# Raw Bass kernel for a gated cross-attention block with query-axis softmax, followed by a top-1 mixture-of-experts block

A Trainium2 kernel in raw Bass, reviewed for correctness before it was run.

## The reference

~~~python
import numpy as np
import jax
import jax.numpy as jnp
def _softmax(x, axis=-1):
    return jax.nn.softmax(x, axis=axis)
def _gelu(x):
    return jax.nn.gelu(x, approximate=True)
def _silu(x):
    return jax.nn.silu(x)
def _sigmoid(x):
    return jax.nn.sigmoid(x)
def _layernorm(x, axis=-1, eps=1e-05):
    m = jnp.mean(x, axis=axis, keepdims=True)
    v = jnp.var(x, axis=axis, keepdims=True)
    return (x - m) / jnp.sqrt(v + eps)
def _scatter_add(tgt, idx, src, axis=0):
    return tgt.at[idx].add(src)
def _segment_sum(src, seg, n):
    return jax.ops.segment_sum(src, seg, n)
kernel_name = 'mk_flamingo_gated_d1_seqx_r4_3d1d4a'
def setup_inputs(seed: int=0):
    np.random.seed(seed)
    _w = jnp.asarray
    def _rec_inputs():
        import jax
        import jax.numpy as jnp
        _rk = jax.random.key(seed)
        x = -0.0002928 + 1 * jax.random.normal(jax.random.fold_in(_rk, 1), (8, 512, 256), jnp.float32)
        _lenS = 512 - jax.random.randint(jax.random.fold_in(_rk, 7), (8,), 0, max(1, 512 // 4) + 1, jnp.int32)
        _lenS2 = 512 - jax.random.randint(jax.random.fold_in(_rk, 8), (8,), 0, max(1, 512 // 4) + 1, jnp.int32)
        _ctx_1024P = jax.random.normal(jax.random.fold_in(_rk, 11), (8, 16, 256), jnp.float32)
        _ctx_1024c = jax.random.dirichlet(jax.random.fold_in(_rk, 511), 0.3 * jnp.ones((16,), jnp.float32), (8, 512))
        _ctx_1024t = jnp.einsum('bsk,bkd->bsd', _ctx_1024c, _ctx_1024P)
        _ctx_1024t = _ctx_1024t * jax.lax.rsqrt(jnp.mean(jnp.square(_ctx_1024t)) + 1e-12) * 0.953939
        ctx_1024 = -1.39393e-06 + 0.999914 * (_ctx_1024t + 0.3 * jax.random.normal(jax.random.fold_in(_rk, 611), (8, 512, 256), jnp.float32))
        _g = jax.random.normal(jax.random.fold_in(_rk, 9001), (2, 1), jnp.float32)
        _g = jnp.sign(_g) * jnp.maximum(jnp.abs(_g), 1.0) + (_g == 0) * 1.0
        g_xattn = _g[0]
        g_ffn = _g[1]
        return (x, ctx_1024, g_xattn, g_ffn)
    x, ctx_1024, g_xattn, g_ffn = _rec_inputs()
    def _L0_xattn_setup():
        import jax, jax.numpy as jnp
        import numpy as np
        D_MODEL = 256
        N_HEAD = 16
        key = jax.random.key(seed)
        ks = jax.random.split(key, 12)
        B, T, D = (2, 512, D_MODEL)
        s = 1.0 / np.sqrt(D)
        return {'q': jax.random.normal(ks[0], (B, T, D), jnp.float32), 'k': jax.random.normal(ks[1], (B, T, D), jnp.float32), 'v': jax.random.normal(ks[2], (B, T, D), jnp.float32), 'w_q': jax.random.normal(ks[3], (D, D), jnp.float32) * s, 'b_q': jnp.zeros((D,), jnp.float32), 'w_k': jax.random.normal(ks[4], (D, D), jnp.float32) * s, 'b_k': jnp.zeros((D,), jnp.float32), 'w_v': jax.random.normal(ks[5], (D, D), jnp.float32) * s, 'b_v': jnp.zeros((D,), jnp.float32), 'w_o': jax.random.normal(ks[6], (D, D), jnp.float32) * s, 'b_o': jnp.zeros((D,), jnp.float32)}
    _L0_xattn_all = _L0_xattn_setup()
    _L0_xattn_in = {k: v for k, v in _L0_xattn_all.items() if k in ('w_q', 'b_q', 'w_k', 'b_k', 'w_v', 'b_v', 'w_o', 'b_o')}
    del _L0_xattn_all
    def _L0_ffn_setup():
        import jax, jax.numpy as jnp
        import numpy as np
        B, S, H, E = (2, 2048, 256, 8)
        SCALE = 0.5
        key = jax.random.key(seed)
        k1, k2 = jax.random.split(key)
        x = jax.random.normal(k1, (B, S, H), dtype=jnp.float32)
        gate_w = jax.random.normal(k2, (E, H), dtype=jnp.float32) * 0.02
        coeff = SCALE * (1.0 + 0.05 * jnp.arange(E, dtype=jnp.float32))
        expert_w = coeff[:, None, None] * jnp.eye(H, dtype=jnp.float32)
        return {'x': x, 'gate_w': gate_w, 'expert_w': expert_w}
    _L0_ffn_all = _L0_ffn_setup()
    _L0_ffn_in = {k: v for k, v in _L0_ffn_all.items() if k in ('gate_w', 'expert_w')}
    del _L0_ffn_all
    return {'x': x, 'ctx_1024': ctx_1024, 'g_xattn': g_xattn, 'g_ffn': g_ffn, 'L0_xattn_w_q': _L0_xattn_in['w_q'], 'L0_xattn_b_q': _L0_xattn_in['b_q'], 'L0_xattn_w_k': _L0_xattn_in['w_k'], 'L0_xattn_b_k': _L0_xattn_in['b_k'], 'L0_xattn_w_v': _L0_xattn_in['w_v'], 'L0_xattn_b_v': _L0_xattn_in['b_v'], 'L0_xattn_w_o': _L0_xattn_in['w_o'], 'L0_xattn_b_o': _L0_xattn_in['b_o'], 'L0_ffn_gate_w': _L0_ffn_in['gate_w'], 'L0_ffn_expert_w': _L0_ffn_in['expert_w']}
def reference(x, ctx_1024, g_xattn, g_ffn, L0_xattn_w_q, L0_xattn_b_q, L0_xattn_w_k, L0_xattn_b_k, L0_xattn_w_v, L0_xattn_b_v, L0_xattn_w_o, L0_xattn_b_o, L0_ffn_gate_w, L0_ffn_expert_w):
    import jax
    import jax.numpy as jnp
    def _L0_xattn_ref(q, k, v, w_q, b_q, w_k, b_k, w_v, b_v, w_o, b_o):
        import jax, jax.numpy as jnp
        import numpy as np
        D_MODEL = 256
        N_HEAD = 16
        B, T, D = q.shape
        H = N_HEAD
        nd = D // H
        qh = (q @ w_q + b_q).reshape(B, T, H, nd).transpose(0, 2, 1, 3)
        kh = (k @ w_k + b_k).reshape(B, T, H, nd).transpose(0, 2, 1, 3)
        vh = (v @ w_v + b_v).reshape(B, T, H, nd).transpose(0, 2, 1, 3)
        score = jnp.einsum('bhqd,bhkd->bhqk', qh, kh) / jnp.sqrt(jnp.float32(nd))
        causal = jnp.tril(jnp.ones((T, T), dtype=bool))
        score = jnp.where(causal, score, -jnp.inf)
        attn = jax.nn.softmax(score, axis=-2)
        out = jnp.einsum('bhqk,bhkd->bhqd', attn, vh)
        out = out.transpose(0, 2, 1, 3).reshape(B, T, D)
        return out @ w_o + b_o
    def _L0_ffn_ref(x, gate_w, expert_w):
        import jax, jax.numpy as jnp
        import numpy as np
        B, S, H, E = (2, 2048, 256, 8)
        SCALE = 0.5
        scores = jnp.einsum('bsh,eh->bse', x, gate_w)
        chosen = jnp.argmax(scores, axis=-1)
        onehot = jax.nn.one_hot(chosen, gate_w.shape[0], dtype=x.dtype)
        expert_out = jnp.einsum('bsh,efh->bsef', x, expert_w)
        return x + jnp.einsum('bsef,bse->bsf', expert_out, onehot)
    x = x + jnp.tanh(g_xattn[0]) * _L0_xattn_ref(_layernorm(x, axis=-1), ctx_1024, ctx_1024, L0_xattn_w_q, L0_xattn_b_q, L0_xattn_w_k, L0_xattn_b_k, L0_xattn_w_v, L0_xattn_b_v, L0_xattn_w_o, L0_xattn_b_o)
    x = x + jnp.tanh(g_ffn[0]) * _L0_ffn_ref(_layernorm(x, axis=-1), L0_ffn_gate_w, L0_ffn_expert_w)
    return x
_drawn_inputs = setup_inputs
def setup_inputs(seed=0):
    import zlib
    import numpy as np
    out = dict(_drawn_inputs(seed))
    spreads = {'L0_xattn_b_q': (0.0, 0.1),
     'L0_xattn_b_k': (0.0, 0.1),
     'L0_xattn_b_v': (0.0, 0.1),
     'L0_xattn_b_o': (0.0, 0.1)}
    factors = {}
    for name, (base, spread) in spreads.items():
        noise = np.random.default_rng([zlib.crc32(name.encode()), seed]).standard_normal(out[name].shape)
        drawn = base * np.exp(spread * noise) if base else spread * noise
        out[name] = jnp.asarray(drawn.astype(out[name].dtype))
    for name, factor in factors.items():
        out[name] = (out[name] * factor).astype(out[name].dtype)
    return out
~~~

## The kernel

A first version; none has passed the check yet.

The kernel runs eight batches through one software pipeline on five engines. While batch b's 64 score tiles go through matmul, max, exp and PV, batch b+1 is layer-normed, transposed, projected, split into hi and lo float32r parts and restacked through DRAM. Scores are held with keys on partitions, so the query-axis softmax becomes a free-axis reduction, and its normaliser is folded into V. A second loop over 32 row tiles applies layer norm, first-wins argmax routing and the selected expert, with every dependency carried by hand-placed semaphores.

~~~python
from contextlib import ExitStack
import concourse.bass as bass
from concourse import mybir
ALU = mybir.AluOpType
ACT = mybir.ActivationFunctionType
F32 = mybir.dt.float32
F32R = mybir.dt.float32r
BF16 = mybir.dt.bfloat16
AX_X = mybir.AxisListType.X
P = 128
EPS = 1e-5
NEG = -1e30
def attention_moe_kernel(nc, x, ctx, g_xattn, g_ffn, w_q, b_q, w_k, b_k, w_v, b_v, w_o, b_o,
                         gate_w, expert_w, out):
    B, T, D = x.shape
    E = gate_w.shape[0]
    HD = 16
    KD = D // P
    TT = T // P
    NT = B * TT
    PAIRS = P // (2 * HD)
    KB = 64
    NKB = T // KB
    TILES = KD * NKB * PAIRS
    BLOCKS = KD * NKB
    BANKS = 4
    RING = 4
    LAG = 3
    SCALE = HD ** -0.5
    WEIGHT_DMAS = 4 + 2 * KD + 2 + 1 + 2
    STACK_DMAS = 2 * 2 * 4
    assert SCALE == 0.25 and KD == 2 and NKB == 8 and TT == 4 and E == 8 and B >= 3
    PROJ = ("k", 0), ("k", 1), ("q", 0), ("q", 1)
    def queries(kb):
        return T - KB * kb
    def natural(v):
        return v.rearrange("p (kb i) -> p kb i", i=KB)
    def split_order(v, j):
        if PROJ[j][0] == "k":
            return v.rearrange("p (i kb) -> p kb i", kb=NKB)
        return natural(v)
    with ExitStack() as es:
        def sb(name, shape, dt=F32):
            return es.enter_context(nc.sbuf_tensor(name, shape, dt))
        def sem(name):
            return es.enter_context(nc.semaphore(name))
        x_all = sb("x_all", [P, NT, D])
        ctx_in = sb("ctx_in", [P, TT, D])
        xhat = sb("xhat", [P, TT, D])
        ctxT = sb("ctxT", [P, KD, T])
        xhatT = sb("xhatT", [P, KD, T])
        split = sb("split", [P, 4, 2, T], F32R)
        kstack = [sb(f"kstack{h}", [P, PAIRS, 2, T], F32R) for h in range(KD)]
        qstack = [sb(f"qstack{h}", [P, PAIRS, T], F32R) for h in range(KD)]
        v_rows = sb("v_rows", [P, 2, NKB, 2 * PAIRS, 2 * HD])
        v_scaled = sb("v_scaled", [P, RING, PAIRS, 2 * HD])
        probs = sb("probs", [P, RING, PAIRS, T])
        neg_max = sb("neg_max", [P, RING, PAIRS])
        z_sum = sb("z_sum", [P, RING, PAIRS])
        z_inv = sb("z_inv", [P, RING, PAIRS])
        attnT = sb("attnT", [P, KD, T])
        wq = sb("wq", [P, KD, D])
        wk = sb("wk", [P, KD, D])
        wv = sb("wv", [P, KD, D])
        wo = sb("wo", [P, KD, D])
        bq = sb("bq", [P, KD])
        bk = sb("bk", [P, KD])
        bv_all = sb("bv_all", [P, 2, D])
        bo_all = sb("bo_all", [P, D])
        gates_in = sb("gates_in", [P, 2])
        gates = sb("gates", [P, 2])
        identity = sb("identity", [P, P])
        identity_bf = sb("identity_bf", [P, P], BF16)
        causal_bf = sb("causal_bf", [P, KB], BF16)
        minus_half = sb("minus_half", [P, TT])
        stats = sb("stats", [P, TT, 6])
        mean_var = sb("mean_var", [P, TT, 2])
        var_eps = sb("var_eps", [P, TT])
        rstd = sb("rstd", [P, TT])
        gate_rows = sb("gate_rows", [E, D])
        gateT = sb("gateT", [P, KD, E])
        expert_rows = split[:].rearrange("p j h t -> p (j h t)").bitcast(F32).rearrange(
            "p (e d) -> p e d", d=D)
        expertT = sb("expertT", [P, KD, E, D])
        first_wins = sb("first_wins", [P, E])
        h_tile = sb("h_tile", [P, D])
        hT = sb("hT", [P, KD, P])
        acc = sb("acc", [P, D])
        best = sb("best", [P, 1])
        is_best = sb("is_best", [P, E])
        ranked = sb("ranked", [P, E])
        top_rank = sb("top_rank", [P, 1])
        onehot = sb("onehot", [P, E])
        scores_ps = es.enter_context(nc.psum_tensor("scores_ps", [P, BANKS, T], F32))
        attn_ps = es.enter_context(nc.psum_tensor("attn_ps", [P, KD, T], F32))
        misc_ps = es.enter_context(nc.psum_tensor("misc_ps", [P, 2, T], F32))
        split_dram = nc.dram_tensor("split_dram", [B, 4, 2, P, T], F32, kind="Internal").ap()
        weights_in = sem("weights_in")
        experts_in = sem("experts_in")
        tokens_in = sem("tokens_in")
        consts_zeroed = sem("consts_zeroed")
        consts_ready = sem("consts_ready")
        zeros_ready = sem("zeros_ready")
        gates_ready = sem("gates_ready")
        wq_scaled = sem("wq_scaled")
        wo_scaled = sem("wo_scaled")
        ln_stats = sem("ln_stats")
        ln_mean_var = sem("ln_mean_var")
        ln_var_eps = sem("ln_var_eps")
        ln_rstd = sem("ln_rstd")
        xhat_ready = sem("xhat_ready")
        resid_ready = sem("resid_ready")
        ctxT_filled = [sem(f"ctxT_filled{k}") for k in range(KD)]
        ctxT_copied = [sem(f"ctxT_copied{k}") for k in range(KD)]
        xhatT_filled = [sem(f"xhatT_filled{k}") for k in range(KD)]
        xhatT_copied = [sem(f"xhatT_copied{k}") for k in range(KD)]
        proj_filled = [sem(f"proj_filled_{a}{m}") for a, m in PROJ]
        proj_hi = [sem(f"proj_hi_{a}{m}") for a, m in PROJ]
        proj_lo = [sem(f"proj_lo_{a}{m}") for a, m in PROJ]
        split_stored = sem("split_stored")
        stack_loaded = [sem(f"stack_loaded{h}") for h in range(KD)]
        v_filled = [sem(f"v_filled{i}") for i in range(2)]
        v_copied = [sem(f"v_copied{i}") for i in range(2)]
        scores_done = sem("scores_done")
        max_done = sem("max_done")
        exp_done = sem("exp_done")
        zinv_done = sem("zinv_done")
        v_scaled_done = sem("v_scaled_done")
        pv_done = sem("pv_done")
        attn_copied = [sem(f"attn_copied{h}") for h in range(KD)]
        y_filled = [sem(f"y_filled{i}") for i in range(2)]
        y_added = [sem(f"y_added{i}") for i in range(2)]
        expertT_filled = sem("expertT_filled")
        expertT_copied = sem("expertT_copied")
        gateT_filled = sem("gateT_filled")
        gateT_copied = sem("gateT_copied")
        h_ready = sem("h_ready")
        hT_filled = sem("hT_filled")
        hT_copied = sem("hT_copied")
        logits_done = sem("logits_done")
        pick = sem("pick")
        experts_done = [sem(f"experts_done{c}") for c in range(4)]
        acc_step = sem("acc_step")
        row_ready = sem("row_ready")
        row_stored = sem("row_stored")
        x_t = x.rearrange("b (t p) d -> b p t d", p=P)
        ctx_t = ctx.rearrange("b (t p) d -> b p t d", p=P)
        out_t = out.rearrange("b (t p) d -> (b t) p d", p=P)
        block = es.enter_context(nc.Block())
        @block.sync
        def _(sp):
            def on_all(v):
                return v.rearrange("(a n) -> a n", a=1).partition_broadcast(P)
            def load_tokens(c):
                sp.dma_start(x_all[:, bass.ds(TT * c, TT), :],
                             x_t[bass.ds(c, 1)].rearrange("a p t d -> (a p) t d")).then_inc(tokens_in, 16)
                sp.dma_start(ctx_in[:], ctx_t[bass.ds(c, 1)].rearrange("a p t d -> (a p) t d"))\
                    .then_inc(tokens_in, 16)
            def store_split(c):
                for j in range(4):
                    sp.wait_ge(proj_lo[j], c + 1)
                    sp.wait_ge(proj_hi[j], c + 1)
                    sp.dma_start(split_dram[bass.ds(c, 1), j].rearrange("a h p t -> (a p) h t"),
                                 split[:, j].bitcast(F32)).then_inc(split_stored, 16)
            def load_stack(c, h):
                for a, stack in enumerate((kstack[h], qstack[h])):
                    for head in range(2):
                        for prod in range(4):
                            part = prod % 2 if a == 0 else prod // 2
                            src = split_dram[bass.ds(c, 1), 2 * a + h, part].rearrange(
                                "a (g s d) t -> s (a d) g t", s=2, d=HD)[head]
                            row = 64 * head + HD * prod
                            dst = stack[row:row + HD, :, head, :] if a == 0 else stack[row:row + HD, :, :]
                            sp.dma_start(dst.bitcast(F32), src).then_inc(stack_loaded[h], 16)
            load_tokens(0)
            for dst, w in ((wk, w_k), (wv, w_v), (wq, w_q), (wo, w_o)):
                sp.dma_start(dst[:], w.rearrange("(k p) n -> p k n", p=P)).then_inc(weights_in, 16)
            for dst, v in ((bq, b_q), (bk, b_k)):
                for k in range(KD):
                    sp.dma_start(dst[:, k:k + 1], v.rearrange("(k p a) -> k p a", p=P, a=1)[k])\
                        .then_inc(weights_in, 16)
            for i in range(2):
                sp.dma_start(bv_all[:, i, :], on_all(b_v)).then_inc(weights_in, 16)
            sp.dma_start(bo_all[:], on_all(b_o)).then_inc(weights_in, 16)
            for i, g in enumerate((g_xattn, g_ffn)):
                sp.dma_start(gates_in[:, i:i + 1], on_all(g)).then_inc(weights_in, 16)
            sp.dma_start(gate_rows[:], gate_w).then_inc(experts_in, 16)
            def iteration(b, first=False, last=False):
                if not last:
                    sp.wait_ge(ctxT_filled[0], b + 1)
                    sp.wait_ge(ctxT_filled[1], b + 1)
                    load_tokens(b + 1)
                if first:
                    store_split(b)
                    sp.wait_ge(split_stored, 64 * (b + 1))
                    load_stack(b, 0)
                else:
                    sp.wait_ge(scores_done, TILES * b)
                load_stack(b, 1)
                if not last:
                    store_split(b + 1)
                    sp.wait_ge(split_stored, 64 * (b + 2))
                    sp.wait_ge(scores_done, TILES * b + TILES // 2)
                    load_stack(b + 1, 0)
            iteration(0, first=True)
            with sp.Fori(1, B - 1) as b:
                iteration(b)
            sp.dma_start(expert_rows, expert_w.rearrange("e (k p) h -> p (e k) h", p=P))\
                .then_inc(experts_in, 16)
            iteration(B - 1, last=True)
            with sp.Fori(0, NT) as i:
                sp.wait_ge(row_ready, i + 1)
                sp.dma_start(out_t[bass.ds(i, 1)].rearrange("a p d -> (a p) d"),
                             x_all[:, bass.ds(i, 1), :].rearrange("p a d -> p (a d)"))\
                    .then_inc(row_stored, 16)
            sp.wait_ge(row_stored, 16 * NT)
        @block.gpsimd
        def _(pool):
            nc.gpsimd.memset(identity[:], 0.0)
            nc.gpsimd.memset(identity_bf[:], 0.0)
            nc.gpsimd.memset(causal_bf[:], 0.0)
            nc.gpsimd.memset(minus_half[:], -0.5).then_inc(consts_zeroed, 1)
            pool.wait_ge(consts_zeroed, 1)
            for m in (identity, identity_bf):
                nc.gpsimd.affine_select(out=m[:], in_=m[:], compare_op=ALU.not_equal, fill=1.0, base=0,
                                        pattern=[[-1, P]], channel_multiplier=1)
            for s in range(2):
                half = causal_bf[KB * s:KB * (s + 1), :]
                last = nc.gpsimd.affine_select(out=half, in_=half, compare_op=ALU.is_ge, fill=NEG, base=0,
                                               pattern=[[1, KB]], channel_multiplier=-1)
            last.then_inc(consts_ready, 1)
            def rstd_of(c):
                pool.wait_ge(ln_var_eps, c + 1)
                nc.gpsimd.tensor_tensor(rstd[:], var_eps[:], minus_half[:], ALU.pow).then_inc(ln_rstd, 1)
            def residual(c):
                pool.wait_ge(xhat_ready, c + 1)
                for t in range(TT):
                    row = x_all[:, bass.ds(TT * c + t, 1), :].rearrange("p a d -> p (a d)")
                    last = nc.gpsimd.tensor_tensor(row, row, bo_all[:], ALU.add)
                last.then_inc(resid_ready, 1)
            def scale_v(b, blk):
                if blk < 0:
                    b, blk = b - 1, blk + BLOCKS
                pool.wait_ge(zinv_done, BLOCKS * b + blk + 1)
                if isinstance(b, int) and BLOCKS * b + blk < RING:
                    pass
                else:
                    pool.wait_ge(pv_done, BLOCKS * b + blk - RING + 1)
                if blk == 0:
                    pool.wait_ge(v_copied[0], b + 1)
                    pool.wait_ge(v_copied[1], b + 1)
                h, kb = divmod(blk, NKB)
                slot = blk % RING
                rows = v_rows[:, bass.ds(b % 2, 1), kb, PAIRS * h:PAIRS * (h + 1), :]
                rows = rows.rearrange("p a g d -> p (a g) d")
                nc.gpsimd.tensor_tensor(v_scaled[:, slot], rows,
                                        z_inv[:, slot, :].unsqueeze(2).to_broadcast([P, PAIRS, 2 * HD]),
                                        ALU.mult).then_inc(v_scaled_done, 1)
            def iteration(b, first=False, last=False):
                for blk in range(BLOCKS):
                    if not (first and blk < 2):
                        scale_v(b, blk - 2)
                    if blk == 2 and not last:
                        rstd_of(b + 1)
                    if blk == 4 and not last:
                        residual(b + 1)
            pool.wait_ge(wo_scaled, 1)
            rstd_of(0)
            residual(0)
            iteration(0, first=True)
            with pool.Fori(1, B - 1) as b:
                iteration(b)
            iteration(B - 1, last=True)
            scale_v(B, -2)
            scale_v(B, -1)
            with pool.Fori(0, NT) as i:
                rstd_of(i + B)
        @block.tensor
        def _(pe):
            def transpose_ctx(c, k):
                if k == 0:
                    pe.wait_ge(tokens_in, 32 * (c + 1))
                if not (isinstance(c, int) and c == 0):
                    pe.wait_ge(v_copied[k], c)
                for t in range(TT):
                    last = nc.tensor.transpose(misc_ps[:, k, P * t:P * (t + 1)],
                                               ctx_in[:, t, P * k:P * (k + 1)], identity[:])
                last.then_inc(ctxT_filled[k], 1)
            def transpose_xhat(c, k, after_y):
                if k == 0:
                    pe.wait_ge(xhat_ready, c + 1)
                if after_y:
                    pe.wait_ge(y_added[k], c - 1)
                else:
                    pe.wait_ge(proj_lo[k], c + 1)
                for t in range(TT):
                    last = nc.tensor.transpose(misc_ps[:, k, P * t:P * (t + 1)],
                                               xhat[:, t, P * k:P * (k + 1)], identity[:])
                last.then_inc(xhatT_filled[k], 1)
            def project(c, j):
                a, m = PROJ[j]
                src, w = (ctxT, wk) if a == "k" else (xhatT, wq)
                for k in range(KD):
                    pe.wait_ge(ctxT_copied[k] if a == "k" else xhatT_copied[k], c + 1)
                for k in range(KD):
                    last = nc.tensor.matmul(misc_ps[:, m, :], w[:, k, P * m:P * (m + 1)], src[:, k, :],
                                            start=(k == 0), stop=(k == KD - 1))
                last.then_inc(proj_filled[j], 1)
            def project_v(c, i):
                pe.wait_ge(proj_lo[2 + i], c + 1)
                for t in range(2):
                    cols = slice(P * (2 * i + t), P * (2 * i + t + 1))
                    for k in range(KD):
                        last = nc.tensor.matmul(misc_ps[:, i, D * t:D * (t + 1)], ctxT[:, k, cols],
                                                wv[:, k, :], start=(k == 0), stop=(k == KD - 1))
                last.then_inc(v_filled[i], 1)
            def project_out(c, i, bank_free, count):
                pe.wait_ge(bank_free, count)
                for h in range(KD):
                    pe.wait_ge(attn_copied[h], c + 1)
                for t in range(2):
                    cols = slice(P * (2 * i + t), P * (2 * i + t + 1))
                    for h in range(KD):
                        last = nc.tensor.matmul(misc_ps[:, i, D * t:D * (t + 1)], attnT[:, h, cols],
                                                wo[:, h, :], start=(h == 0), stop=(h == KD - 1))
                last.then_inc(y_filled[i], 1)
            def keys_of(h, g, kb):
                return kstack[h][:, g].rearrange("p s (i kb) -> p (s i) kb", kb=NKB)[:, :, kb]
            def score(b, n, first):
                blk, g = divmod(n, PAIRS)
                h, kb = divmod(blk, NKB)
                L = queries(kb)
                if kb == 0 and g == 0:
                    pe.wait_ge(stack_loaded[h], 16 * STACK_DMAS * (b + 1))
                if not (first and n < BANKS):
                    pe.wait_ge(exp_done, TILES * b + n - BANKS + 1)
                s = scores_ps[:, n % BANKS, :]
                nc.tensor.matmul(s[:, 0:L], keys_of(h, g, kb),
                                 qstack[h][:, g, KB * kb:T], start=True, stop=False)
                nc.tensor.matmul(s[:, 0:KB], identity_bf[:], causal_bf[:], start=False, stop=True)\
                    .then_inc(scores_done, 1)
            def times_v(b, blk, first=False):
                if blk < 0:
                    b, blk = b - 1, blk + BLOCKS
                h, kb = divmod(blk, NKB)
                if kb == 0 and not first:
                    pe.wait_ge(attn_copied[h], b)
                pe.wait_ge(v_scaled_done, BLOCKS * b + blk + 1)
                slot = blk % RING
                for g in range(PAIRS):
                    last = nc.tensor.matmul(attn_ps[32 * g:32 * (g + 1), h, KB * kb:T],
                                            v_scaled[:, slot, g, :], probs[:, slot, g, 0:queries(kb)],
                                            start=(kb == 0), stop=(kb == NKB - 1))
                last.then_inc(pv_done, 1)
            def prepare(c, n, after_y=True):
                if n == 1:
                    transpose_ctx(c, 0)
                if n == 2:
                    transpose_ctx(c, 1)
                if n == 6:
                    project(c, 0)
                if n == 11:
                    project(c, 1)
                if n == 18:
                    transpose_xhat(c, 0, after_y)
                if n == 20:
                    transpose_xhat(c, 1, after_y)
                if n == 24:
                    project(c, 2)
                if n == 28:
                    project(c, 3)
                if n == 34:
                    project_v(c, 0)
                if n == 38:
                    project_v(c, 1)
            def iteration(b, first=False, last=False):
                for n in range(TILES):
                    score(b, n, first)
                    if n % PAIRS == 0 and not (first and n < LAG * PAIRS):
                        times_v(b, n // PAIRS - LAG, first)
                    if not first and n in (14, 16):
                        i = (n - 14) // 2
                        if last:
                            project_out(b - 1, i, v_copied[i], B)
                        else:
                            project_out(b - 1, i, proj_lo[i], b + 2)
                    if not last:
                        prepare(b + 1, n, after_y=not first)
            pe.wait_ge(consts_ready, 1)
            for n in range(TILES):
                if n == 6:
                    pe.wait_ge(weights_in, 16 * WEIGHT_DMAS)
                    pe.wait_ge(wq_scaled, 2)
                prepare(0, n, after_y=False)
            pe.wait_ge(zeros_ready, 1)
            iteration(0, first=True)
            with pe.Fori(1, B - 1) as b:
                iteration(b)
            iteration(B - 1, last=True)
            for blk in range(-LAG, 0):
                times_v(B, blk)
            for i in range(2):
                project_out(B - 1, i, y_added[i], B - 1)
            pe.wait_ge(experts_in, 32)
            for e in range(E):
                if e < BANKS:
                    pe.wait_ge(exp_done, B * TILES)
                else:
                    pe.wait_ge(expertT_copied, e - BANKS + 1)
                for k in range(KD):
                    for f in range(KD):
                        last = nc.tensor.transpose(
                            scores_ps[:, e % BANKS, D * k + P * f:D * k + P * (f + 1)],
                            expert_rows[:, KD * e + f, P * k:P * (k + 1)], identity[:])
                last.then_inc(expertT_filled, 1)
            pe.wait_ge(attn_copied[0], B)
            for k in range(KD):
                last = nc.tensor.transpose(attn_ps[:, 0, E * k:E * (k + 1)],
                                           gate_rows[:, P * k:P * (k + 1)], identity[0:E, 0:E])
            last.then_inc(gateT_filled, 1)
            pe.wait_ge(gateT_copied, 1)
            pe.wait_ge(expertT_copied, E)
            pe.wait_ge(y_added[0], B)
            pe.wait_ge(y_added[1], B)
            with pe.Fori(0, NT) as i:
                pe.wait_ge(h_ready, i + 1)
                for k in range(KD):
                    last = nc.tensor.transpose(misc_ps[:, 0, P * k:P * (k + 1)],
                                               h_tile[:, P * k:P * (k + 1)], identity[:])
                last.then_inc(hT_filled, 1)
                pe.wait_ge(hT_copied, i + 1)
                for k in range(KD):
                    last = nc.tensor.matmul(misc_ps[:, 1, 0:E], hT[:, k, :], gateT[:, k, :],
                                            start=(k == 0), stop=(k == KD - 1))
                last.then_inc(logits_done, 1)
                for c in range(4):
                    for k in range(KD):
                        last = nc.tensor.matmul(
                            scores_ps[:, c, :], hT[:, k, :],
                            expertT[:, k, 2 * c:2 * c + 2, :].rearrange("p e f -> p (e f)"),
                            start=(k == 0), stop=(k == KD - 1))
                    last.then_inc(experts_done[c], 1)
        @block.scalar
        def _(act):
            act.wait_ge(weights_in, 16 * WEIGHT_DMAS)
            nc.scalar.activation(gates[:], gates_in[:], ACT.Tanh).then_inc(gates_ready, 1)
            nc.scalar.mul(wq[:], wq[:], SCALE).then_inc(wq_scaled, 1)
            nc.scalar.mul(bq[:], bq[:], SCALE).then_inc(wq_scaled, 1)
            act.wait_ge(wq_scaled, 2)
            def copy(dst, src, filled, count, copied):
                act.wait_ge(filled, count)
                nc.scalar.copy(dst, src).then_inc(copied, 1)
            def split_hi(c, j):
                a, m = PROJ[j]
                act.wait_ge(proj_filled[j], c + 1)
                if not (isinstance(c, int) and c == 0):
                    act.wait_ge(split_stored, 64 * c)
                nc.scalar.activation(split_order(split[:, j, 0, :], j), natural(misc_ps[:, m, :]),
                                     ACT.Identity,
                                     bias=(bk if a == "k" else bq)[:, m:m + 1]).then_inc(proj_hi[j], 1)
            def copy_attn(b, h):
                act.wait_ge(pv_done, BLOCKS * b + NKB * (h + 1))
                if not (isinstance(b, int) and b == 0):
                    act.wait_ge(y_filled[1], b)
                nc.scalar.copy(attnT[:, h, :], attn_ps[:, h, :]).then_inc(attn_copied[h], 1)
            def exps(b, n, first):
                blk, g = divmod(n, PAIRS)
                slot = blk % RING
                act.wait_ge(max_done, TILES * b + n + 1)
                if g == 0 and not (first and blk < RING):
                    act.wait_ge(pv_done, BLOCKS * b + blk - RING + 1)
                L = queries(blk % NKB)
                nc.scalar.activation(probs[:, slot, g, 0:L], scores_ps[:, n % BANKS, 0:L], ACT.Exp,
                                     bias=neg_max[:, slot, g:g + 1],
                                     accum_out=z_sum[:, slot, g:g + 1]).then_inc(exp_done, 1)
            def prepare(c, n):
                if n == 3:
                    if not (isinstance(c, int) and c == 0):
                        act.wait_ge(v_filled[1], c)
                    copy(ctxT[:, 0, :], misc_ps[:, 0, :], ctxT_filled[0], c + 1, ctxT_copied[0])
                if n == 8:
                    split_hi(c, 0)
                if n == 13:
                    split_hi(c, 1)
                if n == 20:
                    if not (isinstance(c, int) and c == 0):
                        act.wait_ge(proj_filled[3], c)
                    copy(xhatT[:, 0, :], misc_ps[:, 0, :], xhatT_filled[0], c + 1, xhatT_copied[0])
                if n == 26:
                    split_hi(c, 2)
                if n == 31:
                    split_hi(c, 3)
            def iteration(b, first=False, last=False):
                for n in range(TILES):
                    if not last:
                        prepare(b + 1, n)
                    if n == 11 and not first:
                        copy_attn(b - 1, 1)
                    if n == 43:
                        copy_attn(b, 0)
                    exps(b, n, first)
            for n in range(TILES):
                prepare(0, n)
            iteration(0, first=True)
            with act.Fori(1, B - 1) as b:
                iteration(b)
            iteration(B - 1, last=True)
            copy_attn(B - 1, 1)
            for e in range(E):
                act.wait_ge(expertT_filled, e + 1)
                nc.scalar.copy(expertT[:, :, e, :],
                               scores_ps[:, e % BANKS, :].rearrange("p (k f) -> p k f", k=KD))\
                    .then_inc(expertT_copied, 1)
            copy(gateT[:].rearrange("p k e -> p (k e)"), attn_ps[:, 0, 0:KD * E], gateT_filled, 1,
                 gateT_copied)
            with act.Fori(0, NT) as i:
                copy(hT[:].rearrange("p k t -> p (k t)"), misc_ps[:, 0, 0:D], hT_filled, i + 1, hT_copied)
        @block.vector
        def _(dve):
            for h in range(KD):
                nc.vector.memset(kstack[h][0:64, :, 1, :].bitcast(F32), 0.0)
                nc.vector.memset(kstack[h][64:128, :, 0, :].bitcast(F32), 0.0)
            nc.vector.memset(v_rows[:], 0.0).then_inc(zeros_ready, 1)
            for e in range(E):
                nc.vector.memset(first_wins[:, e:e + 1], float(E - e))
            dve.wait_ge(gates_ready, 1)
            nc.vector.tensor_scalar(wo[:], wo[:], gates[:, 0:1], None, ALU.mult)
            nc.vector.tensor_scalar(bo_all[:], bo_all[:], gates[:, 0:1], None, ALU.mult)\
                .then_inc(wo_scaled, 1)
            def tile_stats(c, t, row):
                nc.vector.bn_stats(stats[:, t, :], row)
            def split_lo(c, j):
                a, m = PROJ[j]
                dve.wait_ge(proj_hi[j], c + 1)
                nc.vector.scalar_tensor_tensor(
                    split_order(split[:, j, 1, :], j), natural(misc_ps[:, m, :]),
                    (bk if a == "k" else bq)[:, m:m + 1],
                    split_order(split[:, j, 0, :], j).bitcast(F32), ALU.add, ALU.subtract).then_inc(proj_lo[j], 1)
            def copy_v(c, i):
                dve.wait_ge(v_filled[i], c + 1)
                for s in range(2):
                    for head in range(2):
                        dst = v_rows[64 * head:64 * (head + 1), bass.ds(c % 2, 1),
                                     4 * i + s:4 * i + s + 3:2, :, HD * head:HD * (head + 1)]
                        src = misc_ps[64 * s:64 * (s + 1), i, :].rearrange(
                            "p (t g s d) -> p s t g d", t=2, s=2, d=HD)[:, head]
                        bias = bv_all[64 * s:64 * (s + 1)].rearrange(
                            "p t (g s d) -> p s t g d", s=2, d=HD)[:, head]
                        last = nc.vector.tensor_tensor(dst.rearrange("p a t g d -> p (a t) g d"), src,
                                                       bias, ALU.add)
                last.then_inc(v_copied[i], 1)
            def add_y(b, i):
                dve.wait_ge(y_filled[i], b + 1)
                dve.wait_ge(resid_ready, b + 1)
                rows = x_all[:, bass.ds(TT * b + 2 * i, 2), :]
                nc.vector.tensor_tensor(rows, misc_ps[:, i, :].rearrange("p (t d) -> p t d", t=2), rows,
                                        ALU.add).then_inc(y_added[i], 1)
            def maxes(b, n, first):
                blk, g = divmod(n, PAIRS)
                dve.wait_ge(scores_done, TILES * b + n + 1)
                nc.vector.tensor_reduce(neg_max[:, blk % RING, g:g + 1],
                                        scores_ps[:, n % BANKS, 0:queries(blk % NKB)], AX_X, ALU.max,
                                        negate=True).then_inc(max_done, 1)
            def invert_z(b, blk):
                if blk < 0:
                    b, blk = b - 1, blk + BLOCKS
                dve.wait_ge(exp_done, TILES * b + PAIRS * (blk + 1))
                nc.vector.reciprocal(z_inv[:, blk % RING, :], z_sum[:, blk % RING, :])\
                    .then_inc(zinv_done, 1)
            def prepare(c, n):
                if n < TT:
                    if n == 0:
                        dve.wait_ge(tokens_in, 32 * (c + 1))
                    row = x_all[:, bass.ds(TT * c + n, 1), :].rearrange("p a d -> p (a d)")
                    last = nc.vector.bn_stats(stats[:, n, :], row)
                    if n == TT - 1:
                        last.then_inc(ln_stats, 1)
                if n == 5:
                    dve.wait_ge(ln_stats, c + 1)
                    for t in range(TT):
                        last = nc.vector.bn_aggr(mean_var[:, t, :], stats[:, t, :])
                    last.then_inc(ln_mean_var, 1)
                    if not (isinstance(c, int) and c == 0):
                        dve.wait_ge(v_filled[1], c)
                    dve.wait_ge(ctxT_filled[1], c + 1)
                    nc.vector.tensor_copy(ctxT[:, 1, :], misc_ps[:, 1, :]).then_inc(ctxT_copied[1], 1)
                if n == 7:
                    dve.wait_ge(ln_mean_var, c + 1)
                    nc.vector.tensor_scalar(var_eps[:], mean_var[:, :, 1], EPS, None, ALU.add)\
                        .then_inc(ln_var_eps, 1)
                if n == 10:
                    split_lo(c, 0)
                if n == 15:
                    split_lo(c, 1)
                if 11 <= n < 11 + TT:
                    t = n - 11
                    if t == 0:
                        dve.wait_ge(ln_rstd, c + 1)
                        if not (isinstance(c, int) and c == 0):
                            dve.wait_ge(xhatT_filled[1], c)
                    row = x_all[:, bass.ds(TT * c + t, 1), :].rearrange("p a d -> p (a d)")
                    last = nc.vector.tensor_scalar(xhat[:, t, :], row, mean_var[:, t, 0:1],
                                                   rstd[:, t:t + 1], ALU.subtract, ALU.mult)
                    if t == TT - 1:
                        last.then_inc(xhat_ready, 1)
                if n == 22:
                    dve.wait_ge(xhatT_filled[1], c + 1)
                    if not (isinstance(c, int) and c == 0):
                        dve.wait_ge(proj_filled[3], c)
                    nc.vector.tensor_copy(xhatT[:, 1, :], misc_ps[:, 1, :]).then_inc(xhatT_copied[1], 1)
                if n == 28:
                    split_lo(c, 2)
                if n == 33:
                    split_lo(c, 3)
                if n == 38:
                    copy_v(c, 0)
                if n == 44:
                    copy_v(c, 1)
            def iteration(b, first=False, last=False):
                for n in range(TILES):
                    if not last:
                        prepare(b + 1, n)
                    if n in (18, 20) and not first:
                        add_y(b - 1, (n - 18) // 2)
                    if n % PAIRS == 0 and not (first and n < 2 * PAIRS):
                        invert_z(b, n // PAIRS - 2)
                    maxes(b, n, first)
            for n in range(TILES):
                if n == 38:
                    dve.wait_ge(zeros_ready, 1)
                prepare(0, n)
            iteration(0, first=True)
            with dve.Fori(1, B - 1) as b:
                iteration(b)
            iteration(B - 1, last=True)
            invert_z(B, -2)
            invert_z(B, -1)
            for i in range(2):
                add_y(B - 1, i)
            for i in range(2):
                dve.wait_ge(y_added[i], B)
            PICKS = 4
            with dve.Fori(0, NT) as i:
                row = x_all[:, bass.ds(i, 1), :].rearrange("p a d -> p (a d)")
                nc.vector.bn_stats(stats[:, 0, :], row).then_inc(ln_stats, 1)
                dve.wait_ge(ln_stats, B + i + 1)
                nc.vector.bn_aggr(mean_var[:, 0, :], stats[:, 0, :]).then_inc(ln_mean_var, 1)
                dve.wait_ge(ln_mean_var, B + i + 1)
                nc.vector.tensor_scalar(var_eps[:, 0:1], mean_var[:, 0, 1:2], EPS, None, ALU.add)\
                    .then_inc(ln_var_eps, 1)
                dve.wait_ge(ln_rstd, B + i + 1)
                nc.vector.tensor_scalar(h_tile[:], row, mean_var[:, 0, 0:1], rstd[:, 0:1], ALU.subtract,
                                        ALU.mult).then_inc(h_ready, 1)
                dve.wait_ge(logits_done, i + 1)
                logits = misc_ps[:, 1, 0:E]
                nc.vector.reduce_max(best[:], logits, AX_X).then_inc(pick, 1)
                dve.wait_ge(pick, PICKS * i + 1)
                nc.vector.scalar_tensor_tensor(ranked[:], logits, best[:], first_wins[:], ALU.is_equal,
                                               ALU.mult).then_inc(pick, 1)
                dve.wait_ge(pick, PICKS * i + 2)
                nc.vector.reduce_max(top_rank[:], ranked[:], AX_X).then_inc(pick, 1)
                dve.wait_ge(pick, PICKS * i + 3)
                nc.vector.tensor_scalar(onehot[:], ranked[:], top_rank[:], None, ALU.is_equal)\
                    .then_inc(pick, 1)
                dve.wait_ge(pick, PICKS * i + 4)
                for e in range(E):
                    if e % 2 == 0:
                        dve.wait_ge(experts_done[e // 2], i + 1)
                    if e:
                        dve.wait_ge(acc_step, E * i + e)
                    nc.vector.scalar_tensor_tensor(
                        acc[:], scores_ps[:, e // 2, D * (e % 2):D * (e % 2 + 1)], onehot[:, e:e + 1],
                        h_tile[:] if e == 0 else acc[:], ALU.mult, ALU.add).then_inc(acc_step, 1)
                dve.wait_ge(acc_step, E * i + E)
                nc.vector.scalar_tensor_tensor(row, acc[:], gates[:, 1:2], row, ALU.mult, ALU.add)\
                    .then_inc(row_ready, 1)
_INS = ["x", "ctx_1024", "g_xattn", "g_ffn", "L0_xattn_w_q", "L0_xattn_b_q", "L0_xattn_w_k",
        "L0_xattn_b_k", "L0_xattn_w_v", "L0_xattn_b_v", "L0_xattn_w_o", "L0_xattn_b_o",
        "L0_ffn_gate_w", "L0_ffn_expert_w"]
def kernel(**inputs):
    import numpy as _np
    import concourse.bacc as _bacc
    from concourse import mybir as _mybir
    from concourse.bass_utils import run_bass_kernel_spmd as _run
    nc = _bacc.Bacc("TRN2", target_bir_lowering=False, num_devices=1)
    arrays, args = {}, []
    for name in _INS:
        a = _np.ascontiguousarray(inputs[name])
        arrays[f"in_{name}"] = a
        args.append(nc.dram_tensor(f"in_{name}", a.shape, _mybir.dt.from_np(a.dtype),
                                   kind="ExternalInput").ap())
    shape = tuple(inputs["x"].shape)
    args.append(nc.dram_tensor("out_x", shape, _mybir.dt.float32, kind="ExternalOutput").ap())
    attention_moe_kernel(nc, *args)
    r = _run(nc, [arrays], core_ids=[0])
    return r.results[0]["out_x"]
~~~

## The check

The check is the build for the chip, then a run in the instruction-level simulator with its race detector on. The run must end, and the outputs must be finite and agree with the reference within bounds. The ways it can end:

A. it passes
B. a data race: two accesses to the same memory (SBUF, PSUM or DRAM) that nothing orders, a PSUM bank conflict among them
C. a semaphore race: a wait that different increments can meet, or an increment or clear that is not ordered with a wait and can change what the wait sees
D. deadlock or hang: instructions wait on each other for ever, whether the build finds the cycle, the simulator stops, or the run times out
E. NaN or inf turns up in an output or on the way
F. wrong values: finite, but they differ from the reference by more than the check allows
G. a read of memory that was never written or still holds another tile's data, or an access out of bounds
H. the build refuses the kernel: no space, an operand or instruction that the hardware rules do not allow, or a check of the builder such as low-precision accumulation
I. the chip stops the program with an error

## The review, before the run

**Space.** The SBUF tensors add up to about 198 KiB per partition: `x_all` 32, `probs` 32, `kstack` 32, and 16 each for `qstack`, `split`, `v_rows` and `expertT`, plus the rest. The Trainium skill's SBUF page gives about 208 KiB usable. PSUM is 4+2+2 banks, exactly eight.

**Score ring.** `score` waits `exp_done >= 64b+n-3`, so bank n%4 has been read by both max and exp before it is rewritten. `neg_max` is safe through the same wait. `probs`, `z_sum`, `z_inv` and `v_scaled` have four slots. `exps` at g==0 waits `pv_done >= 16b+blk-3`. That implies `v_scaled_done` and `zinv_done` for blk-4, so the missing direct wait in `invert_z` is covered transitively.

**misc_ps banks.** Each bank goes through ctx transpose, K, y of b-1, xhat transpose, Q and V. Each handover has a wait: `ctxT_copied`, `proj_lo[i] >= b+2`, `y_added[k] >= c-1`, `xhatT_copied`, `proj_lo[2+i]`, then `v_copied[k] >= c`. `split_lo` waits `proj_hi`, so ACT and DVE never share a bank. The last trip switches to `v_copied[i] >= 8`, and the tail to `y_added[i] >= 7`; both counts are right.

**attn_ps and attnT.** `times_v` at kb==0 waits `attn_copied[h] >= b`. `copy_attn` waits `pv_done` and `y_filled[1] >= b`. The four column groups start separately in one bank but in different quadrants, which the skill's PSUM page treats as independent.

**DMA.** There are 13 weight DMAs against `WEIGHT_DMAS` = 13. A stack load is 16 DMAs, or 256 per half. `split_stored` rises 64 per batch and is waited in full before the next batch is stored. `load_stack(b,1)` waits for all scores of b-1, and `load_stack(b+1,0)` for the first 32 of b. `expert_rows` aliases `split`, but it is loaded only after `split_stored` reaches 512.

**v_rows.** `copy_v(b+1)` reuses the buffer of b-1. By DVE step 36, `exp_done >= 64b+32` implies `pv_done >= 16b+4`, so Pool has finished with b-1.

**Deadlock.** PE can lead ACT by four tiles. The tight pairs were walked:
- PE 16 needs DVE 15.
- PE 18 needs `add_y` at DVE 18, which needs PE 14.
- DVE 11 needs Pool's `rstd_of`, which sits behind `scale_v(b,0)` and so behind DVE 8.
- ACT 43 needs PE 40.

All are reachable, and so are the prologue and the tail.

**Layout.** Key position i*8+kb holds key 64kb+i, and `keys_of` reads it that way. The zero halves of `kstack` and `v_rows` are set before use. `copy_v` maps kb = 4i+2t+s. The mask keeps j >= i, assuming `affine_select` counts partitions from the slice start. Every key keeps its diagonal query, so no softmax row is empty.

**FFN loop.** Self-waits cover stats, mean, `pick` and `acc_step`. PE rewrites the expert and logit banks only after `h_ready` of the next row, which follows DVE's last read. `ln_*` counts continue from 8. First-wins ranking matches argmax. Scores are rebuilt from four hi/lo products and the other matmuls, the bf16 mask matmul apart, are fp32, so routing flips should be rare.

**Least trust.** The float32r operands come first. `kstack` and `qstack` are filled through F32 bitcasts by memset and DMA, then read as float32r with a stride-8 stationary pattern. If the build requires a rounding producer, it refuses. The F32 bitcast on the DMA does avoid a cast, which HWDGE cannot do. Next come `ALU.pow` on Pool, the `b % 2` register index, fp32 output at partition 96, and score and PV groups whose `stop` covers only part of their columns. No ordering fault was found.

A 0.51, B 0.08, C 0.04, D 0.05, E 0.02, F 0.10, G 0.03, H 0.16, I 0.01

Forecast: A

## The result

The version failed with a data race.

~~~text
RaceCondition: Serialization hazard (Pool instruction with Q7 core 4 reading SBUF partitions 64-79 then Pool instruction with Q7 core 0 reading SBUF partitions 64-79): the earlier instruction is Pool instruction #11 and engine Pool is only synchronized with Pool instructions through #8 when the current instruction issues; two Q7 cores both reading, or both writing, the same 16 SBUF partitions at the same time can corrupt data and hang the Pool engine (seen on trn2 hardware). Make the Pool engine wait for the earlier instruction's completion before it issues the current one.
Earlier instruction:
I-351 :  PL TensorScalarAffineSelect out=[dt.bfloat16@identity_bf_set:[[128, 128], [1, 128]]] in=[R[Pool_val_1065353216_352], dt.bfloat16@identity_bf_set:[[128, 128], [1, 128]]] base=0 pattern=[[-1, 128]] channel_multiplier=1 compare_op=AluOpType.not_equal fill_value=nan 
Current instruction:
I-357 :  PL TensorScalarAffineSelect out=[dt.bfloat16@causal_bf_set+4096:[[64, 64], [1, 64]]] in=[R[Pool_val_-246811958_358], dt.bfloat16@causal_bf_set+4096:[[64, 64], [1, 64]]] base=0 pattern=[[1, 64]] channel_multiplier=-1 compare_op=AluOpType.is_ge fill_value=nan  update:S[consts_ready]++1
~~~

## The repair

A later version passed the same check. Against the failing version:

~~~diff
--- before.py
+++ after.py
@@ -122,6 +122,7 @@
         v_filled = [sem(f"v_filled{i}") for i in range(2)]
         v_copied = [sem(f"v_copied{i}") for i in range(2)]
         scores_done = sem("scores_done")
+        half_scored = [sem(f"half_scored{h}") for h in range(KD)]
         max_done = sem("max_done")
         exp_done = sem("exp_done")
         zinv_done = sem("zinv_done")
@@ -195,12 +196,12 @@
                     sp.wait_ge(split_stored, 64 * (b + 1))
                     load_stack(b, 0)
                 else:
-                    sp.wait_ge(scores_done, TILES * b)
+                    sp.wait_ge(half_scored[1], b)
                 load_stack(b, 1)
                 if not last:
                     store_split(b + 1)
                     sp.wait_ge(split_stored, 64 * (b + 2))
-                    sp.wait_ge(scores_done, TILES * b + TILES // 2)
+                    sp.wait_ge(half_scored[0], b + 1)
                     load_stack(b + 1, 0)
             iteration(0, first=True)
             with sp.Fori(1, B - 1) as b:
@@ -224,11 +225,12 @@
             for m in (identity, identity_bf):
                 nc.gpsimd.affine_select(out=m[:], in_=m[:], compare_op=ALU.not_equal, fill=1.0, base=0,
                                         pattern=[[-1, P]], channel_multiplier=1)
-            for s in range(2):
-                half = causal_bf[KB * s:KB * (s + 1), :]
-                last = nc.gpsimd.affine_select(out=half, in_=half, compare_op=ALU.is_ge, fill=NEG, base=0,
+            for rows, base, done in ((P, KB, consts_zeroed), (KB, 0, consts_ready)):
+                last = nc.gpsimd.affine_select(out=causal_bf[0:rows], in_=causal_bf[0:rows],
+                                               compare_op=ALU.is_ge, fill=NEG, base=base,
                                                pattern=[[1, KB]], channel_multiplier=-1)
-            last.then_inc(consts_ready, 1)
+                last.then_inc(done, 1)
+                pool.wait_ge(done, 2 if rows == P else 1)
             def rstd_of(c):
                 pool.wait_ge(ln_var_eps, c + 1)
                 nc.gpsimd.tensor_tensor(rstd[:], var_eps[:], minus_half[:], ALU.pow).then_inc(ln_rstd, 1)
@@ -335,8 +337,10 @@
                 if not (first and n < BANKS):
                     pe.wait_ge(exp_done, TILES * b + n - BANKS + 1)
                 s = scores_ps[:, n % BANKS, :]
-                nc.tensor.matmul(s[:, 0:L], keys_of(h, g, kb),
-                                 qstack[h][:, g, KB * kb:T], start=True, stop=False)
+                product = nc.tensor.matmul(s[:, 0:L], keys_of(h, g, kb),
+                                           qstack[h][:, g, KB * kb:T], start=True, stop=False)
+                if n % (NKB * PAIRS) == NKB * PAIRS - 1:
+                    product.then_inc(half_scored[h], 1)
                 nc.tensor.matmul(s[:, 0:KB], identity_bf[:], causal_bf[:], start=False, stop=True)\
                     .then_inc(scores_done, 1)
             def times_v(b, blk, first=False):
@@ -577,13 +581,13 @@
                         last.then_inc(ln_stats, 1)
                 if n == 5:
                     dve.wait_ge(ln_stats, c + 1)
-                    for t in range(TT):
-                        last = nc.vector.bn_aggr(mean_var[:, t, :], stats[:, t, :])
-                    last.then_inc(ln_mean_var, 1)
                     if not (isinstance(c, int) and c == 0):
                         dve.wait_ge(v_filled[1], c)
                     dve.wait_ge(ctxT_filled[1], c + 1)
                     nc.vector.tensor_copy(ctxT[:, 1, :], misc_ps[:, 1, :]).then_inc(ctxT_copied[1], 1)
+                    for t in range(TT):
+                        last = nc.vector.bn_aggr(mean_var[:, t, :], stats[:, t, :])
+                    last.then_inc(ln_mean_var, 1)
                 if n == 7:
                     dve.wait_ge(ln_mean_var, c + 1)
                     nc.vector.tensor_scalar(var_eps[:], mean_var[:, :, 1], EPS, None, ALU.add)\
@@ -644,6 +648,7 @@
                 row = x_all[:, bass.ds(i, 1), :].rearrange("p a d -> p (a d)")
                 nc.vector.bn_stats(stats[:, 0, :], row).then_inc(ln_stats, 1)
                 dve.wait_ge(ln_stats, B + i + 1)
+                nc.vector.memset(best[:], 0.0)
                 nc.vector.bn_aggr(mean_var[:, 0, :], stats[:, 0, :]).then_inc(ln_mean_var, 1)
                 dve.wait_ge(ln_mean_var, B + i + 1)
                 nc.vector.tensor_scalar(var_eps[:, 0:1], mean_var[:, 0, 1:2], EPS, None, ALU.add)\
~~~

## Which parts matter

Each of these was run through the same check:

- the repair without its part at lines 198 to 198 (from `sp.wait_ge(scores_done, TILES * b)`) of the failing version: passed the check
- the repair without its part at lines 338 to 339 (from `nc.tensor.matmul(s[:, 0:L], keys_of(h, g, kb),`) of the failing version: deadlocked ("DeadlockException: Deadlock detected! / simulate(): machine quiescent with 5 timeline(s) still parked — deadlock: /   core 0 I-131: parked on SemWait { wait: SyncWait { sync_type: semaphore, id: 143, ant_name: Some("half_scored0"), wait_mode: sem_ge_imm, wait_value: Some(1), wait_reg: None }, receive_overhead_ns: 0 }")
- the repair without its part at lines 580 to 582 (from `for t in range(TT):`) of the failing version: failed with a data race ("RaceCondition: Single-core race (core 0) / WRITE(mean_var) without proper synchronization with prior op WRITE(mean_var) which is DVE instruction #20, but this WRITE is only synchronized with DVE instructions through #19. / Prior Instruction I-2728 : DVE BNStatsAggregate wait:S[ln_stats]>=1 out=[dt.float32@mean_var_set:[[8, 128], [1, 2]]] in=[dt.float32@stats_set:[[24, 128], [1, 6]]] ")
- the repair without its part at lines 587 to 647 (from `if n == 7:`) of the failing version: deadlocked ("DeadlockException: Deadlock detected! / simulate(): machine quiescent with 29 timeline(s) still parked — deadlock: /   core 0 I-2008: parked on SemWait { wait: SyncWait { sync_type: semaphore, id: 119, ant_name: Some("xhatT_filled0"), wait_mode: sem_ge_imm, wait_value: Some(1), wait_reg: None }, receive_overhead_ns: 8 }")
- only the part of the repair at lines 125 to 125 (from `max_done = sem("max_done")`) of the failing version: failed with a data race, as before
- only the part of the repair at lines 580 to 582 (from `for t in range(TT):`) of the failing version: failed with a data race, as before

## Why

The fault is in the Pool engine's constant set-up. Four memsets are followed by `pool.wait_ge(consts_zeroed, 1)`. After it come four `affine_select` calls with no wait between them: `identity`, `identity_bf`, then `half = causal_bf[KB * s:KB * (s + 1), :]` for s = 0 and s = 1.

The last call starts at partition 64. The tool prints it as `causal_bf_set+4096`, and 4096 = 64 rows × 64 columns. In the 128-partition select on `identity_bf`, partitions 64-79 belong to Q7 core 4. In the select that starts at 64, the tool gives them to core 0, so it counts cores from the operand's start.

The Trainium skill's GPSIMD page says a core goes on to the next instruction once its own share is done. Core 0 can therefore finish its rows of `identity_bf` and of the s = 0 half, and begin reading 64-79 while core 4 still reads 64-79 for `identity_bf`. No byte is shared: one reads `identity_bf`, the other `causal_bf`. The hazard is two cores on one group of 16 partitions.

The message says Pool is synchronised through #8 while the earlier select is #11. The only Pool self-wait before the selects is the one on `consts_zeroed`. The s = 0 half raised no such conflict: it starts at partition 0, so cores 0-3 keep their own partitions.

The repair's hunk that replaces `for s in range(2):` removes the fault. The first select now covers all 128 rows with base 64. It keeps i >= p - 64, which masks rows 64-127 and leaves rows 0-63 untouched. The second covers rows 0-63 with base 0. Both start at partition 0, so each group always meets the same core. This removes the condition itself. The hunk also makes Pool wait for each of the two selects. Whether those waits are needed, and whether one wait before the s = 1 half would have been enough, was not run.

The hunk was run neither alone nor removed. It is tied to the fault by the message, which names the very call it replaces.

The other hunks do not touch these Pool instructions:

- **Semaphore list (line 125) alone:** the same race came back.
- **Deleting `bn_aggr` (580-582) alone:** the same race came back.
- **The `half_scored[1]` wait (198):** the repair passed without it.
- **Without the increments (338-339):** it deadlocked. In SP's first `iteration(0, first=True)`, the wait on `half_scored[0]` stands before `load_stack(b + 1, 0)`. PE's score tile n = 31 of that iteration would have raised it, and that increment is gone. This shows only that wait and increment belong together.
- **Without the deletion (580-582):** `bn_aggr` runs twice at n == 5. The second write of `mean_var` is unordered with the first, which is the race reported.
- **Without the insertions (587-647):** the prologue has no `bn_aggr`. DVE at n == 7 waits for an `ln_mean_var` increment that no earlier line makes. `xhat_ready`, later in DVE's code, is never raised. PE stays before its xhat transposes, and ACT at n == 20 waits on `xhatT_filled[0]`.

The last three are results of half-applied edits. They do not show that the original `scores_done` waits or the original place of `bn_aggr` were wrong. The need for the `half_scored` scheme as a whole, for the moved `bn_aggr` and for `memset(best[:], 0.0)` is not settled. The constant hunk alone was not run.

## On a chip

Possibly: the tool message says two Q7 cores reading the same 16 partitions at once "can corrupt data and hang the Pool engine (seen on trn2 hardware)". The GPSIMD page supports one core running ahead of another, since consecutive Pool instructions are no barrier between cores. It does not say that cores are counted from an operand's start, so the shared group and the harm rest on the message alone. Core 0 would have to be a whole instruction ahead of core 4, and no chip run of this kernel is shown.

## The review in hindsight

The review reached the faulty call and tested only its values: "The mask keeps j >= i, assuming `affine_select` counts partitions from the slice start." It did not ask which Q7 core serves a slice that starts at partition 64, or what the other cores may still be doing.

Its ordering checks followed buffers and semaphores between engines and DVE's own waits. The order among Pool's constant set-up instructions is not among them, yet the review concluded "No ordering fault was found" and gave B 0.08.

The code gave the cue. The `consts_zeroed` wait stands before all four selects and none stands between them. Three start at partition 0, and the s = 1 half starts at 64. The Trainium skill's GPSIMD page warns that Pool program order does not hold one core behind another. It words the danger as reading what another core wrote and does not say that cores are counted from the operand's start, so both the read-against-read form and the shifted cores had to be suspected from there.

The place named least trustworthy, the float32r operands filled through F32 bitcasts, is unchanged in the version that passed. So are `ALU.pow` on Pool and the `b % 2` index.

## What to carry to other kernels

In hand-synchronised code, list Pool instructions in issue order with their start partitions. When one starts at a different partition from an unfinished earlier one, the same 16 partitions can fall to two Q7 cores, and the checker refused that here although the reported conflict was read against read and the tensors differ. Starting both mask selects at partition 0 and shifting `base`, together with Pool's waits on them, was part of the version that passed; the message itself asks for a wait on the earlier instruction. Judge a hunk by a run that leaves the kernel whole: removing half of a moved or paired edit can bring a deadlock or a race of its own, as three of the runs here did.
